# A change to a kernel

A Trainium2 kernel in raw Bass. Each change is traced through the code before it is run; then its result is given, and at the end why.

## The inputs

From the reference program:

~~~python
kernel_name = 'mk_xattn_ffn_d1_seqx_r4_236a9b'
_drawn_inputs = setup_inputs
def setup_inputs(seed: int=0):
    np.random.seed(seed)
    _w = jnp.asarray
    def _rec_inputs():
        import jax
        import jax.numpy as jnp
        _rk = jax.random.key(seed)
        x = -0.0002928 + 1 * jax.random.normal(jax.random.fold_in(_rk, 1), (2, 1024, 256), jnp.float32)
        _lenS = 1024 - jax.random.randint(jax.random.fold_in(_rk, 7), (2,), 0, max(1, 1024 // 4) + 1, jnp.int32)
        _lenS2 = 154 - jax.random.randint(jax.random.fold_in(_rk, 8), (2,), 0, max(1, 154 // 4) + 1, jnp.int32)
        _ctx_1024P = jax.random.normal(jax.random.fold_in(_rk, 11), (2, 16, 256), jnp.float32)
        _ctx_1024c = jax.random.dirichlet(jax.random.fold_in(_rk, 511), 0.3 * jnp.ones((16,), jnp.float32), (2, 154))
        _ctx_1024t = jnp.einsum('bsk,bkd->bsd', _ctx_1024c, _ctx_1024P)
        _ctx_1024t = _ctx_1024t * jax.lax.rsqrt(jnp.mean(jnp.square(_ctx_1024t)) + 1e-12) * 0.953939
        ctx_1024 = 0.000227908 + 0.99994 * (_ctx_1024t + 0.3 * jax.random.normal(jax.random.fold_in(_rk, 611), (2, 154, 256), jnp.float32))
        return (x, ctx_1024)
    x, ctx_1024 = _rec_inputs()
    def _L0_xattn_setup():
        import jax, jax.numpy as jnp
        import numpy as np
        HEADS = 16
        key = jax.random.key(seed)
        ks = jax.random.split(key, 6)
        b, n, m, dim = (2, 512, 128, 256)
        s = dim ** (-0.5)
        return {'x': jax.random.normal(ks[0], (b, n, dim), jnp.float32), 'mem': jax.random.normal(ks[1], (b, m, dim), jnp.float32), 'Wq': jax.random.normal(ks[2], (dim, dim), jnp.float32) * s, 'Wkv': jax.random.normal(ks[3], (dim, 2 * dim), jnp.float32) * s, 'Wout': jax.random.normal(ks[4], (dim, dim), jnp.float32) * s, 'bout': jnp.zeros((dim,), jnp.float32)}
    _L0_xattn_all = _L0_xattn_setup()
    _L0_xattn_in = {k: v for k, v in _L0_xattn_all.items() if k in ('Wq', 'Wkv', 'Wout', 'bout')}
    del _L0_xattn_all
    def _L0_ffn_setup():
        import jax, jax.numpy as jnp
        import numpy as np
        key = jax.random.key(seed)
        k0, k1, k2, k3 = jax.random.split(key, 4)
        B, S, D, F, E = (8, 512, 256, 512, 8)
        x = jax.random.normal(k0, (B, S, D), dtype=jnp.float32)
        Wg = jax.random.normal(k1, (D, E), dtype=jnp.float32) * 0.02
        W1 = jax.random.normal(k2, (E, D, F), dtype=jnp.float32) * 0.02
        W2 = jax.random.normal(k3, (E, F, D), dtype=jnp.float32) * 0.02
        return {'x': x, 'Wg': Wg, 'W1': W1, 'W2': W2}
    _L0_ffn_all = _L0_ffn_setup()
    _L0_ffn_in = {k: v for k, v in _L0_ffn_all.items() if k in ('Wg', 'W1', 'W2')}
    del _L0_ffn_all
    return {'x': x, 'ctx_1024': ctx_1024, 'L0_xattn_Wq': _L0_xattn_in['Wq'], 'L0_xattn_Wkv': _L0_xattn_in['Wkv'], 'L0_xattn_Wout': _L0_xattn_in['Wout'], 'L0_xattn_bout': _L0_xattn_in['bout'], 'L0_ffn_Wg': _L0_ffn_in['Wg'], 'L0_ffn_W1': _L0_ffn_in['W1'], 'L0_ffn_W2': _L0_ffn_in['W2']}
def setup_inputs(seed=0):
    import zlib
    import numpy as np
    out = dict(_drawn_inputs(seed))
    spreads = {'L0_xattn_bout': (0.0, 0.1)}
    factors = {'L0_ffn_Wg': 4.095, 'L0_ffn_W1': 3.907, 'L0_ffn_W2': 3.83}
    for name, (base, spread) in spreads.items():
        noise = np.random.default_rng([zlib.crc32(name.encode()), seed]).standard_normal(out[name].shape)
        drawn = base * np.exp(spread * noise) if base else spread * noise
        out[name] = jnp.asarray(drawn.astype(out[name].dtype))
    for name, factor in factors.items():
        out[name] = (out[name] * factor).astype(out[name].dtype)
    return out
~~~

## The kernel

This version passes the check below. Parts that the changes do not touch are left out, as marked.

~~~python
from contextlib import ExitStack
import concourse.bass as bass
from concourse import mybir
F32 = mybir.dt.float32
BF16 = mybir.dt.bfloat16
I32 = mybir.dt.int32
U32 = mybir.dt.uint32
U16 = mybir.dt.uint16
ALU = mybir.AluOpType
ACT = mybir.ActivationFunctionType
AX = mybir.AxisListType
P = 128
NB = 2
S = 1024
M = 154
D = 256
KT = D // P
H = 16
HD = D // H
NG = 4
GH = H // NG
J = M + S
JT = -(-J // P)
JP = JT * P
QT = S // P
T = NB * S
TT = T // P
E = 8
F = 512
FT = F // P
CAP = T // E
NS = (T + E * (P - 1)) // P + 1
SCALE = float(HD) ** -0.5
EPS = 1e-5
NPROD = 6
# ... lines 36 to 42 stand in the diff
NS = -(-NS // RING) * RING
NS_MOST = (T // P + E // 2) // RING * RING
NOWHERE = 1 << 20
# ... lines 46 to 52 stand in the diff
STEP_TILES = [[0], [5, 6], [4, 7], [3, 8, 9], [1], [2]]
assert sorted(sum(STEP_TILES, [])) == list(range(JT))
STEPS = []
for _tiles in STEP_TILES:
    _col = first_query(_tiles[0]) if len(_tiles) == 1 else 0
    STEPS.append([])
    for _t in _tiles:
        STEPS[-1].append((_t, first_query(_t), _col))
        _col += S - first_query(_t)
# ... lines 62 to 72 left out
def split_at_bank(c0, c1):
    out = []
    while c0 < c1:
        c = min(c1, (c0 // 512 + 1) * 512)
        out.append((c0, c))
        c0 = c
# ... lines 79 to 84 left out
def xattn_ffn(nc, x, ctx, Wq, Wkv, Wout, bout, Wg, W1, W2, out, rows_d, qd, kd, force_shift=False):
    es = ExitStack()
    with es:
        def sb(name, shape, dt=F32):
            return es.enter_context(nc.sbuf_tensor(name, shape, dt))
        def sem(name):
            return es.enter_context(nc.semaphore(name))
        xres = sb("xres", [P, TT, D])
        wts = sb("wts", [P, E * KT * F + E * FT * D])
        w1_sb = wts[:, 0:E * KT * F]
        w2_sb = wts[:, E * KT * F:]
# ... lines 96 to 103 stand in the diff
        c0 += GH * QT
        shift = piece_f[:, c0:c0 + GH * QT].bitcast(BF16).rearrange("p (q h c) -> p q h c", q=QT, h=GH)
        c0 += GH * QT
        shiftT = piece_f[0:2 * GH, c0:c0 + S // 2].bitcast(BF16)
        mid = sb("mid", [P, NB * NG * S])
        xcT = mid[:, 0:NB * KT * JP].rearrange("p (b k n) -> p b k n", b=NB, k=KT)
        oT = mid[:, :].rearrange("p (b g n) -> p b g n", b=NB, g=NG)
        c0 = NB * KT * JP
        bias = mid[:, c0:c0 + D]
# ... lines 113 to 115 left out
        q_st = [sb(f"q_st{i}", [SROWS, GH, S], BF16) for i in range(2)]
        k_st = [sb(f"k_st{i}", [SROWS, GH, JP], BF16) for i in range(2)]
        v_st = [sb(f"v_st{i}", [P, JT, GH, VC]) for i in range(2)]
        flat_t = sb("pbuf", [P, TT * XW])
        flat = flat_t[:, :]
        pbuf = flat[:, 0:2 * GH * S].rearrange("p (a h n) -> p a h n", a=2, h=GH)
        xn = flat[:, 0:TT * D].rearrange("p (t n) -> p t n", t=TT)
        rows = flat[:, :].rearrange("p (t n) -> p t n", t=TT)
        ctx_sb = flat[:, TT * D:TT * D + NB * 2 * D].rearrange("p (b t n) -> p b t n", b=NB, t=2)
        WK0 = TT * D
        c0 = WK0 + NB * 2 * D
        wq_sb = flat[:, c0:c0 + KT * D].rearrange("p (k n) -> p k n", k=KT)
# ... lines 128 to 142 stand in the diff
        ones_b = sb("ones_b", [P, P], BF16)
        seen = sb("seen", [P, P])
        irow = sb("irow", [P, 1], I32)
        ir2 = sb("ir2", [P, 1], I32)
        fcol = sb("fcol", [P, P])
        frow = sb("frow", [P, 4])
        stats = sb("stats", [P, TT, 6])
        mv = sb("mv", [P, TT, 2])
        ve = sb("ve", [P, TT])
        rstd = sb("rstd", [P, TT])
        nt1 = sb("nt1", [P, TT])
# ... lines 154 to 161 stand in the diff
        st_ps = [ps[:, 1024 * i:1024 * i + 1024] for i in range(NST)]
        o_ps = ps[:, 1024 * NST:1024 * NST + 1024]
        x_in = [sem(f"x_in{i}") for i in range(4)]
        qk_out = [sem(f"qk_out{i}") for i in range(NPIECES)]
# ... lines 166 to 174 left out
        ctx_in = sem("ctx_in")
        w_in = sem("w_in")
        w2_small = sem("w2_small")
        bias_in = sem("bias_in")
        ident_made = sem("ident_made")
        iota_made = sem("iota_made")
        st_made = sem("st_made")
        tri_made = sem("tri_made")
        heads_made = sem("heads_made")
        dve_step = sem("dve_step")
        ve_done = sem("ve_done")
        sqrt_done = sem("sqrt_done")
        xn_done = sem("xn_done")
        pad_done = sem("pad_done")
        tr_done = sem("tr_done")
        proj_ready = sem("proj_ready")
        hi_done = sem("hi_done")
        lo_done = sem("lo_done")
        mid_done = sem("mid_done")
# ... lines 194 to 203 stand in the diff
        v_in = sem("v_in")
        biased = sem("biased")
        st_ready = sem("st_ready")
# ... lines 207 to 210 left out
        w1_in = sem("w1_in")
        w2_in = sem("w2_in")
# ... lines 213 to 242 left out
        fh_ready = sem("fh_ready")
        fg_done = sem("fg_done")
        fw_done = sem("fw_done")
# ... lines 246 to 263 stand in the diff
        def work(n):
            a = mid[:, work_at[0]:work_at[0] + n]
            work_at[0] += n
            assert work_at[0] <= NB * NG * S
# ... lines 268 to 281 left out
        def rwork(i, n):
            buf, at = route[i]
# ... lines 284 to 325 left out
        ROUNDS = len(SHIFTS[0]) + len(SHIFTS[1])
        jint = sb("jint", [P, 4], I32)
        digit = sb("digit", [P, ROUNDS, 4])
# ... lines 329 to 333 left out
        warm = sb("warm", [1, 1])
# ... lines 335 to 341 left out
        def _(sp):
            xr = x.rearrange("b (t p) d -> p (b t) d", p=P)
            n = TT // 4
            for i in range(4):
                sp.dma_start(xres[:, i * n:(i + 1) * n, :], xr[:, i * n:(i + 1) * n, :]).then_inc(x_in[i], 16)
                if i == 1:
                    sp.dma_start(wq_sb[:, :, :], Wq.rearrange("(k p) n -> p k n", p=P)).then_inc(w_in, 16)
                    sp.dma_start(wkv_sb[:, :, :], Wkv.rearrange("(k p) n -> p k n", p=P)).then_inc(w_in, 16)
            sp.dma_start(wout_sb[:, :, :], Wout.rearrange("(k p) n -> p k n", p=P)).then_inc(w2_small, 16)
            sp.dma_start(wg_sb[:, :, :], Wg.rearrange("(k p) n -> p k n", p=P)).then_inc(w2_small, 16)
            sp.dma_start(bias[:, :], bout.partition_broadcast(P)).then_inc(bias_in, 16)
            def store_pieces(i0, i1):
                for i in range(i0, i1):
                    kind, b, m, n0, w = JOBS[QK[i]]
                    sp.wait_ge(mid_done, i + 1)
                    sp.wait_ge(low_done, i + 1)
                    dst = (qd if kind == "q" else kd)[b, m, :, :, n0:n0 + w]
                    sp.dma_start(dst.rearrange("c p n -> p c n"), piece[:, i % NPIECES, :, 0:w]).then_inc(qk_out[i % NPIECES], 16)
            def stage(pa, b, m):
                for c in range(NPROD):
                    for st, src, part, w in ((q_st, qd, QPART, S), (k_st, kd, KPART, J)):
# ... lines 363 to 381 stand in the diff
                sp.wait_ge(flag_done, g0 // (2 * KT) + 1)
                fl = sp.value_load(flag[0:1, bass.ds(g0 // (2 * KT), 1)], min_val=0, max_val=1)
                with sp.If(fl > 0):
# ... lines 385 to 403 stand in the diff
                             rows[:, 4 * c:4 * c + 4, :]).then_inc(rows_sent, 16)
            for u in range(RING):
                sp.wait_ge(sent[u], 16 * (NS_MOST // RING))
            sp.wait_ge(texp_done, 2)
            fl = sp.value_load(more[0:1, 0:1], min_val=0, max_val=1)
            with sp.If(fl > 0):
                for u in range(RING):
# ... lines 411 to 418 stand in the diff
                                    base=0, pattern=[[-1, P]], channel_multiplier=1).then_inc(ident_made, 1)
            nc.gpsimd.iota(icol, pattern=[[1, P]], base=0, channel_multiplier=0).then_inc(iota_made, 1)
            nc.gpsimd.iota(irow[:, :], pattern=[[0, 1]], base=0, channel_multiplier=1).then_inc(iota_made, 1)
            nc.gpsimd.iota(jint[:, :], pattern=[[1, 4]], base=0, channel_multiplier=0).then_inc(iota_made, 1)
            nc.gpsimd.iota(tok[:, :], pattern=[[P, TT]], base=1, channel_multiplier=1).then_inc(iota_made, 1)
            nc.gpsimd.iota(slot_no[:, :], pattern=[[P, NS]], base=NOWHERE, channel_multiplier=1).then_inc(iota_made, 1)
# ... lines 425 to 439 stand in the diff
            pool.wait_ge(st_made, made)
            for i in range(2):
                nc.gpsimd.memset(v_st[i][0:J - (JT - 1) * P, JT - 1, :, HD:HD + 1], 1.0).then_inc(st_made, 1)
                made += 1
            pool.wait_ge(st_made, made)
            nc.gpsimd.memset(tri[:, :], 0.0).then_inc(tri_made, 1)
            pool.wait_ge(tri_made, 1)
# ... lines 447 to 455 stand in the diff
                                      v_all[:, bass.ds(b, 1), :, bass.ds(g * (GH * HD), GH * HD)]
# ... lines 457 to 476 stand in the diff
                    pool.wait_ge(pv_done, it * (2 * NSTEP) + NSTEP * (pa + 1) + 2)
                    load_v(pa, (it + 1) // 2, (it + 1) % 2)
            pool.wait_ge(idx_done, 2)
            pool.wait_ge(rows_sent, 16 * (TT // 4))
            pool.wait_ge(ot_ready, TT)
            def take(u, k, at):
                nc.gpsimd.tensor_tensor(take_ix[u][:, :], slot_tok[:, bass.ds(k, 1)], zero1[:, :], ALU.add).then_inc(took, 1)
                pool.wait_ge(took, at)
# ... lines 485 to 507 left out
            at = 2 * NS_MOST - RING
# ... lines 509 to 513 left out
            with pool.If(fl > 0):
                with pool.Fori(NS_MOST // RING, NS // RING) as it:
# ... lines 516 to 519 left out
                        give(u, it * RING + u, it * (2 * RING) + RING + u + 1)
        @blk.scalar
        def _(act):
# ... lines 523 to 542 stand in the diff
                    w, sl = job[4], nqk % NPIECES
# ... lines 544 to 553 stand in the diff
                    c1 = STEPS[s][-1][2] + S - STEPS[s][-1][1]
                    for r in range(GH):
                        act.wait_ge(st_ready, (g0 * NSTEP + s) * GH + r + 1)
                        if r == 0:
# ... lines 558 to 564 stand in the diff
            for t in range(TT + LAG + 1):
                if t >= 1 and t <= TT:
                    act.wait_ge(ont_ready, t)
                    if t >= 3:
                        act.wait_ge(wo_ready, t - 2)
                    nc.scalar.copy(onT_sb[:, (t - 1) % 2, :], bank(2 + (t - 1) % 2)[:, 0:D]).then_inc(ont_done, 1)
                if t >= 2 and (t - 2) % 4 == 3 and t - 2 < TT:
                    c = (t - 2) // 4
                    act.wait_ge(ve2_done, c + 1)
                    nc.scalar.activation(rstd[:, 4 * c:4 * c + 4], ve[:, 4 * c:4 * c + 4], ACT.Sqrt).then_inc(sqrt2_done, 1)
# ... lines 575 to 613 left out
            with act.If(fl > 0):
                with act.Fori(NS_MOST // RING, NS // RING) as it:
# ... lines 616 to 619 left out
        def _(pe):
            pe.sem_inc(exp_done, NST)
# ... lines 622 to 653 stand in the diff
                        last = nc.tensor.transpose(bk[:, k * M + P:k * M + M],
# ... lines 655 to 684 stand in the diff
                    for (a, z) in split_at_bank(c0, c0 + S - q0):
                        last = nc.tensor.matmul(st_ps[(s * GH + r) % NST][:, a:z], k_st[pa][:, r, t * P:(t + 1) * P],
                                                q_st[pa][:, r, q0 + a - c0:q0 + z - c0], start=True, stop=True)
                last.then_inc(st_ready, 1)
# ... lines 689 to 694 stand in the diff
                else:
                    pe.wait_ge(mask_done, g0 * ((NSTEP - 1) * GH) + s * GH)
                for (t, a, z, dc) in pieces:
                    for r in range(GH):
                        last = nc.tensor.matmul(o_ps[32 * r:32 * r + 32, a:z], v_st[pa][:, t, r, :],
                                                pbuf[:, s % 2, r, a + dc:z + dc],
                                                start=(t == 0), stop=(t == STEP_TILES[-1][-1]), skip_group_check=True)
                if half == 1:
                    last.then_inc(pv_done, 1)
            def maxima(pa, g0):
                pe.wait_ge(exp_done, g0 * (NSTEP * GH) + NST)
                i = 0
                for r in range(GH):
                    for qt in range(QT):
                        for (c0, w) in max_pieces(qt):
                            pe.wait_ge(mx_done[pa], (g0 // 2) * (GH * NPIECE) + i + 1)
                            b0 = st_ps[0][:, 512 * (i % 2):512 * (i % 2) + w]
                            last = nc.tensor.matmul(b0, q_st[pa][0:KROWS, r, qt * P:(qt + 1) * P],
                                                    k_st[pa][0:KROWS, r, c0:c0 + w], start=True, stop=True, skip_group_check=True)
                            if c0 + w == M + P * (qt + 1):
                                last = nc.tensor.matmul(b0[:, w - P:w], ident_b[:, :], tri[:, :], start=False, stop=True,
# ... lines 716 to 720 left out
                for qt in range(QT):
                    last = nc.tensor.transpose(bt[:, qt * P:(qt + 1) * P],
# ... lines 723 to 752 left out
            def rows_out(t):
                if t >= 2:
                    pe.wait_ge(on_done, t - 1)
                for g in range(NG):
                    last = nc.tensor.transpose(bank(t % 2)[:, g * P:(g + 1) * P],
                                               oT[:, t // QT, g, (t % QT) * P:(t % QT + 1) * P], ident[:, :])
                last.then_inc(ot_ready, 1)
            def back(t):
# ... lines 761 to 763 left out
                for k in range(KT):
                    last = nc.tensor.transpose(bank(2 + t % 2)[:, k * P:(k + 1) * P], on_sb[:, t % 2, k * P:(k + 1) * P], ident[:, :])
# ... lines 766 to 837 left out
            def ffn_w2(pa, k):
# ... lines 839 to 841 left out
                for kk in range(FT):
                    last = nc.tensor.matmul(bank(6 + pa)[:, 0:D], hT_sb[pa][:, kk * P:(kk + 1) * P],
# ... lines 844 to 869 left out
        def _(v):
            steps = [0]
            def seq(ins):
                steps[0] += 1
                ins.then_inc(dve_step, 1)
                v.wait_ge(dve_step, steps[0])
# ... lines 876 to 887 left out
            def normalise(c, rooted, src, dst, done):
# ... lines 889 to 895 left out
                for t in range(4 * c, 4 * c + 4):
                    nc.vector.tensor_scalar(dst(t), src(t), mv[:, t, 0:1], rstd[:, t:t + 1],
                                            ALU.subtract, ALU.mult).then_inc(done, 1)
            def stats_in(c):
                v.wait_ge(x_in[c], 16)
                for t in range(4 * c, 4 * c + 4):
                    nc.vector.bn_stats(stats[:, t, :], xres[:, t, :]).then_inc(dve_step, 1)
                    steps[0] += 1
                v.wait_ge(dve_step, steps[0])
                for t in range(4 * c, 4 * c + 4):
                    nc.vector.bn_aggr(mv[:, t, :], stats[:, t, :]).then_inc(dve_step, 1)
                    steps[0] += 1
                variances(c, ve_done)
# ... lines 909 to 918 stand in the diff
                    seq(nc.vector.tensor_copy(frow[:, 0:1], irow[:, :]))
                else:
                    seq(nc.vector.tensor_scalar(ic2, icol, val, None, op))
# ... lines 922 to 984 stand in the diff
                i = 0
                for r in range(GH):
                    for qt in range(QT):
                        for j, (c0, w) in enumerate(max_pieces(qt)):
                            v.wait_ge(mx_ready[pa], (g0 // 2) * (GH * NPIECE) + i + 1)
                            nc.vector.reduce_max(mx[:, r, qt, j:j + 1], st_ps[0][:, 512 * (i % 2):512 * (i % 2) + w],
                                                 AX.X).then_inc(mx_done[pa], 1)
                            i += 1
                v.wait_ge(mx_done[pa], (g0 // 2) * (GH * NPIECE) + GH * NPIECE + 2)
                hi = shift[:, :, :, 0].rearrange("p q h -> p h q")
                nc.vector.tensor_reduce(mrow, mx, AX.X, ALU.max, negate=True).then_inc(sh_done[pa], 1)
# ... lines 996 to 998 left out
                nc.vector.tensor_tensor(shift[:, :, :, 1].rearrange("p q h -> p h q"), mrow[:, :, :], hi,
                                        ALU.subtract).then_inc(sh_done[pa], 1)
                v.wait_ge(shT_ready[pa], g0 // 2 + 1)
                nc.vector.tensor_copy(shiftT[:, :], st_ps[0][0:2 * GH, 0:512].bitcast(BF16)).then_inc(shT_ask[pa], 1)
            def masks(g0):
                for s in range(1, NSTEP):
                    for r in range(GH):
                        v.wait_ge(exp_done, (g0 * NSTEP + s) * GH + r + 1 + NST)
                        for (t, q0, c0) in STEPS[s]:
                            w = min(P, S - q0)
                            off = 0
                            if t == 1:
                                w, off = 2 * P - M, M - P
                            a = pbuf[:, s % 2, r, c0:c0 + w]
# ... lines 1013 to 1018 stand in the diff
                    o_ps).then_inc(o_free, 1)
            def group(pa, g0, before_g=None):
                fl = v.value_load(flag[0:1, bass.ds(g0 // (2 * KT), 1)], min_val=0, max_val=1)
                with v.If(fl > 0):
                    take_maxima(pa, g0)
# ... lines 1024 to 1032 stand in the diff
            with v.Fori(0, NG - 1) as it:
                group(1, it * 2 + 1, it * 2)
                group(0, it * 2 + 2, it * 2 + 1)
            group(1, 2 * NG - 1, 2 * NG - 2)
            take_outputs(1, 2 * NG - 1)
            def normalise_heads(t):
                v.wait_ge(ot_ready, t + 1)
                src = bank(t % 2).rearrange("p (g c) -> p g c", c=32)
# ... lines 1041 to 1043 left out
                nc.vector.tensor_tensor(on_sb[:, t % 2, :].rearrange("p (h c) -> p h c", c=HD), src[:, :, 0:HD],
                                        rec[:, t % 2, :, None].broadcast_to([P, H, HD]), ALU.mult).then_inc(on_done, 1)
# ... lines 1046 to 1083 left out
            for half, shifts in enumerate(SHIFTS):
# ... lines 1085 to 1089 left out
                for n, sh in enumerate(shifts):
                    for j in range(1, 4):
                        last = nc.vector.tensor_scalar(r_ge[j - 1], r_key[half], cand[:, j:j + 1], 0.0, ALU.is_ge, ALU.add,
# ... lines 1093 to 1212 left out
        args.append(nc.dram_tensor(name, shape, dtype, kind="Internal").ap())
# ... lines 1214 to 1216 left out
~~~

## The check

Each version is built for the chip and then run in the instruction-level simulator with its race detector on. The run must end, and the outputs must be finite and agree with the reference within bounds. A version can fail by a data race, a semaphore race, a deadlock, NaN or inf, wrong values, a read of memory that it has not written, or a refusal by the build. The simulator fills memory that was never written with NaN and refuses most reads of bytes that still belong to an earlier tile. The race detector takes semaphore waits and drains, with what follows from them, as order. Queue order serves between TensorE's matmuls and transposes, except in the row-tile case below; on another engine it does not order a compute instruction's write after an earlier compute instruction's read, whatever the distance. It also counts as data races, when nothing orders them, two engines on one PSUM bank and 32-partition quadrant, reads included; two matmuls from different row tiles of one tiling mode into one bank and quadrant; and two Pool instructions in which different Q7 cores both read or both write the same 16 partitions, the cores being counted from each operand's start partition. A wait on an engine's compute instruction covers its earlier compute instructions. Most reads of SBUF or PSUM bytes last written under another tensor's name are refused, padding included.

## Change 1, to the kernel above

~~~diff
--- before.py
+++ after.py
@@ -36,7 +36,8 @@
 QPART = [0, 0, 1, 1, 0, 2]
 KPART = [0, 1, 0, 1, 2, 0]
 LAG = 7
-NPIECES = 3
+NPIECES = 10
+NREM = 3
 XW = 2 * D
 RING = 4
 NST = 3
@@ -46,7 +47,7 @@
 KROWS = NPROD * HD
 SROWS = KROWS + 2
 VC = 32
-SAFE = 40.0
+SAFE = 60.0
 NEG = -1.0e30
 def first_query(t):
     return max(0, t * P - M)
@@ -96,8 +97,10 @@
         VN = NB * JT * D
         v_all = wts[:, E * KT * F + E * FT * D - VN:].rearrange("p (b t n) -> p b t n", b=NB, t=JT)
         E_EARLY = (E * FT * D - VN) // (FT * D)
-        piece_f = sb("piece", [P, NPIECES * 3 * 512 // 2])
-        piece = piece_f[:, :].bitcast(BF16).rearrange("p (a c n) -> p a c n", a=NPIECES, c=3)
+        piece = w1_sb[:, 0:NPIECES * 3 * 512 // 2].bitcast(BF16).rearrange("p (a c n) -> p a c n", a=NPIECES, c=3)
+        piece_f = sb("piece_f", [P, 2304])
+        sq = piece_f[:, 0:NREM * 256].bitcast(BF16).rearrange("p (a n) -> p a n", a=NREM)
+        bsum = piece_f[0:1, NREM * 256:NREM * 256 + KT * P]
         mx = piece_f[:, 0:GH * QT * 3].rearrange("p (h q j) -> p h q j", h=GH, q=QT)
         c0 = GH * QT * 3
         mrow = piece_f[:, c0:c0 + GH * QT].rearrange("p (h q) -> p h q", h=GH)
@@ -128,15 +131,13 @@
         c0 += KT * D
         wkv_sb = flat[:, c0:c0 + KT * 2 * D].rearrange("p (k n) -> p k n", k=KT)
         c0 += KT * 2 * D
-        rem = flat[:, c0:c0 + 1024].rearrange("p (a n) -> p a n", a=2)
-        c0 += 1024
-        sq = flat[:, c0:c0 + 512].bitcast(BF16).rearrange("p (a n) -> p a n", a=2)
+        rem = flat[:, c0:c0 + NREM * 512].rearrange("p (a n) -> p a n", a=NREM)
         wout_sb = sb("wout_sb", [P, KT, D])
         wg_sb = sb("wg_sb", [P, KT, E])
         ident = sb("ident", [P, P])
         ident_b = sb("ident_b", [P, P], BF16)
         tri = sb("tri", [P, P], BF16)
-        heads = sb("heads", [P, P], BF16)
+        heads = sb("heads", [P, P])
         same_e = sb("same_e", [P, P], BF16)
         prev_e = sb("prev_e", [P, P], BF16)
         before = sb("before", [P, P], BF16)
@@ -154,8 +155,8 @@
         n2 = sb("n2", [P, 20])
         bnd = sb("bnd", [P, 8])
         flag = sb("flag", [P, NB], I32)
-        bmax = sb("bmax", [P, NB])
-        ball = sb("ball", [P, NB])
+        bpeak = sb("bpeak", [P, NB, KT, 2])
+        zeros_b = sb("zeros_b", [P, P], BF16)
         ps = es.enter_context(nc.psum_tensor("ps", [P, 4096], F32))
         def bank(i):
             return ps[:, 512 * i:512 * i + 512]
@@ -194,10 +195,9 @@
         low_done = sem("low_done")
         vcopy_done = sem("vcopy_done")
         sq_done = sem("sq_done")
-        norm_ready = sem("norm_ready")
+        ones_made = sem("ones_made")
         norm_done = sem("norm_done")
         bound_done = sem("bound_done")
-        all_max = sem("all_max")
         flag_done = sem("flag_done")
         ones_rows = sem("ones_rows")
         rows_sent = sem("rows_sent")
@@ -246,18 +246,30 @@
         fy_ready = sem("fy_ready")
         fy_done = sem("fy_done")
         def jobs_of(b):
-            jobs = [("t", b, q4, k) for q4 in range(2) for k in range(KT)] + [("c", b)]
-            for m in range(KT):
-                jobs += [("q", b, m, n0, 512) for n0 in range(0, S, 512)]
-                jobs += [("k", b, m, n0, min(512, J - n0)) for n0 in range(0, J, 512)]
-            return jobs + [("v", b, t) for t in range(0, JT, 2)]
+            q = [[("q", b, m, n0, 512) for n0 in range(0, S, 512)] for m in range(KT)]
+            k = [[("k", b, m, n0, min(512, J - n0)) for n0 in range(0, J, 512)] for m in range(KT)]
+            v = [("v", b, t) for t in range(0, JT, 2)]
+            flip = [[("t", b, q4, c) for c in range(KT)] for q4 in range(2)]
+            jobs = [("c", b)] + flip[0] + [q[0][0], v[0], k[0][0], v[1]] + flip[1]
+            if b == 0:
+                return jobs + [q[0][1], k[0][1], k[0][2], q[1][0], v[2], q[1][1], v[3], k[1][0], v[4], k[1][1], k[1][2]]
+            return (jobs + [("n", 0), q[0][1], k[0][1], k[0][2], q[1][0], v[2], q[1][1], k[1][0], k[1][1], k[1][2], v[3], v[4]]
+                    + [("n", 1)])
         JOBS = jobs_of(0) + jobs_of(1)
-        NBK = 7
+        NBK = 8
+        def job_bank(jn):
+            return bank((jn - len(JOBS)) % NBK)
+        def flipped(b, end):
+            return b * (1 + 2 * KT) + 1 + (KT * (min(end - M - 1, S - 1) // 512 + 1) if end > M else 0)
         QK = [n for n, j in enumerate(JOBS) if j[0] in "qk"]
         TR = [n for n, j in enumerate(JOBS) if j[0] in "tc"]
         VJ = [n for n, j in enumerate(JOBS) if j[0] == "v"]
         PER_HALF = 5
         PER_B = PER_HALF * KT
+        def n2_col(i):
+            kind, b, m, n0, w = JOBS[QK[i]]
+            return b * PER_B + m * PER_HALF + n0 // 512 + (0 if kind == "q" else S // 512)
+        assert sorted(n2_col(i) for i in range(len(QK))) == list(range(len(QK)))
         def stores(slot, n):
             return len([i for i in range(n) if i % NPIECES == slot])
         work_at = [0]
@@ -363,19 +375,21 @@
                         sp.dma_start(st[pa][c:KROWS:NPROD, :, 0:w],
                                      src[bass.ds(b, 1), bass.ds(m, 1), part[c], GH * HD * pa:GH * HD * (pa + 1), :]
                                      .rearrange("b m (r d) n -> d (b m r) n", d=HD)).then_inc(qk_in[pa], 16)
-            store_pieces(0, PER_B)
-            sp.wait_ge(ones_rows, 2)
+            def weights(es, which, dst, src, landed, k):
+                for e in es:
+                    sp.dma_start(dst[:, e * which:(e + 1) * which].rearrange("p (k n) -> p k n", k=k),
+                                 src[e].rearrange("(k p) n -> p k n", p=P)).then_inc(landed, 16)
+            def first_weights(es):
+                weights(es, KT * F, w1_sb, W1, w1_in, KT)
+            def second_weights(es):
+                weights(es, FT * D, w2_sb, W2, w2_in, FT)
+            store_pieces(0, PER_HALF)
             for i in range(NPIECES):
-                sp.wait_ge(qk_out[i], 16 * stores(i, PER_B))
-            for pa in range(2):
-                stage(pa, 0, 0)
+                sp.wait_ge(qk_out[i], 16 * stores(i, PER_HALF))
+            stage(0, 0, 0)
+            store_pieces(PER_HALF, PER_B)
+            stage(1, 0, 0)
             store_pieces(PER_B, 2 * PER_B)
-            for e in range(E):
-                sp.dma_start(w1_sb[:, e * KT * F:(e + 1) * KT * F].rearrange("p (k n) -> p k n", k=KT),
-                             W1[e].rearrange("(k p) n -> p k n", p=P)).then_inc(w1_in, 16)
-                if e < E_EARLY:
-                    sp.dma_start(w2_sb[:, e * FT * D:(e + 1) * FT * D].rearrange("p (k n) -> p k n", k=FT),
-                                 W2[e].rearrange("(k p) n -> p k n", p=P)).then_inc(w2_in, 16)
             for i in range(NPIECES):
                 sp.wait_ge(qk_out[i], 16 * stores(i, 2 * PER_B))
             def shift_rows(pa, g0):
@@ -385,19 +399,23 @@
                     sp.wait_ge(shT_ask[pa], g0 // 2 + 1)
                     for r in range(GH):
                         sp.dma_start(q_st[pa][KROWS:SROWS, r, :], shiftT[2 * r:2 * r + 2, :]).then_inc(sh_in[pa], 16)
+            sp.wait_ge(lo_done, len(QK))
             shift_rows(0, 0)
-            with sp.Fori(0, NG - 1) as it:
+            first_weights(range(0, 3))
+            for it in range(NG - 1):
                 shift_rows(1, it * 2 + 1)
                 sp.wait_ge(pv_done, it * (2 * NSTEP) + NSTEP + 2)
                 stage(0, (it + 1) // 2, (it + 1) % 2)
+                if it < 2:
+                    first_weights(range(3 + 3 * it, min(6 + 3 * it, E)))
+                else:
+                    second_weights(range(0, E_EARLY))
                 shift_rows(0, it * 2 + 2)
                 sp.wait_ge(pv_done, it * (2 * NSTEP) + 2 * NSTEP + 2)
                 stage(1, (it + 1) // 2, (it + 1) % 2)
             shift_rows(1, 2 * NG - 1)
             sp.wait_ge(v_in, 2 * NG)
-            for e in range(E_EARLY, E):
-                sp.dma_start(w2_sb[:, e * FT * D:(e + 1) * FT * D].rearrange("p (k n) -> p k n", k=FT),
-                             W2[e].rearrange("(k p) n -> p k n", p=P)).then_inc(w2_in, 16)
+            second_weights(range(E_EARLY, E))
             for c in range(TT // 4):
                 sp.wait_ge(xn2_done, 4 * c + 4)
                 sp.dma_start(rows_d.rearrange("(t p) n -> p t n", p=P)[:, 4 * c:4 * c + 4, :],
@@ -411,8 +429,8 @@
                     sp.wait_ge(sent[u], 16 * (NS // RING))
         @blk.gpsimd
         def _(pool):
-            pool.dma_start(ctx_sb[:, :, 0, :], ctx[:, 0:P, :].rearrange("b p d -> p b d")).then_inc(ctx_in, 16)
-            pool.dma_start(ctx_sb[0:M - P, :, 1, :], ctx[:, P:M, :].rearrange("b p d -> p b d")).then_inc(ctx_in, 16)
+            nc.gpsimd.memset(ones_b[:, :], 1.0).then_inc(ones_made, 1)
+            nc.gpsimd.memset(zeros_b[:, :], 0.0).then_inc(ones_made, 1)
             nc.gpsimd.memset(ident[:, :], 0.0).then_inc(ident_made, 1)
             pool.wait_ge(ident_made, 1)
             nc.gpsimd.affine_select(out=ident[:, :], in_=ident[:, :], compare_op=ALU.not_equal, fill=1.0,
@@ -425,15 +443,9 @@
             made = 0
             for i in range(2):
                 nc.gpsimd.memset(v_st[i][:, :, :, :], 0.0).then_inc(st_made, 1)
-                nc.gpsimd.memset(k_st[i][:, :, J:JP].bitcast(F32), 0.0).then_inc(st_made, 1)
+                nc.gpsimd.memset(k_st[i][0:KROWS, :, J:JP].bitcast(F32), 0.0).then_inc(st_made, 1)
                 made += 2
-                pool.wait_ge(st_made, made)
-            for i in range(2):
-                nc.gpsimd.memset(q_st[i][KROWS:SROWS, :, :].rearrange("p h n -> p (h n)").bitcast(F32), 0.0).then_inc(st_made, 1)
-                made += 1
-                pool.wait_ge(st_made, made)
-                nc.gpsimd.memset(k_st[i][KROWS:SROWS, :, 0:J], 1.0).then_inc(ones_rows, 1)
-                pool.wait_ge(ones_rows, i + 1)
+            pool.wait_ge(st_made, made)
             for i in range(2):
                 nc.gpsimd.memset(v_st[i][:, 0:JT - 1, :, HD:HD + 1], 1.0).then_inc(st_made, 1)
                 made += 1
@@ -447,9 +459,6 @@
             nc.gpsimd.affine_select(out=tri[:, :], in_=tri[:, :], compare_op=ALU.is_ge, fill=NEG,
                                     base=0, pattern=[[-1, P]], channel_multiplier=1).then_inc(tri_made, 1)
             nc.gpsimd.memset(zero1[:, :], 0).then_inc(tri_made, 1)
-            def over_partitions(b):
-                pool.wait_ge(bound_done, b + 1)
-                nc.gpsimd.partition_all_reduce(ball[:, b:b + 1], bmax[:, b:b + 1], P, bass.bass_isa.ReduceOp.max).then_inc(all_max, 1)
             def load_v(pa, b, m):
                 g = 2 * m + pa
                 nc.gpsimd.tensor_copy(v_st[pa][:, :, :, 0:HD],
@@ -457,20 +466,17 @@
                                       .rearrange("p b t (h c) -> p (b t) h c", h=GH)).then_inc(v_in, 1)
             for i in range(len(QK)):
                 w = JOBS[QK[i]][4]
-                if i == PER_B:
-                    pool.wait_ge(bias_in, 16)
-                    pool.wait_ge(xn_done, TT)
-                    for t in range(TT):
-                        nc.gpsimd.tensor_tensor(xres[:, t, :], xres[:, t, :], bias, ALU.add).then_inc(biased, 1)
+                if i == PER_B + 1:
                     pool.wait_ge(vcopy_done, len(VJ) // 2)
                     for pa in range(2):
                         load_v(pa, 0, 0)
                 pool.wait_ge(mid_done, i + 1)
-                nc.gpsimd.tensor_tensor(piece[:, i % NPIECES, 2, 0:w], rem[:, i % 2, 0:w],
+                nc.gpsimd.tensor_tensor(piece[:, i % NPIECES, 2, 0:w], rem[:, i % NREM, 0:w],
                                         piece[:, i % NPIECES, 1, 0:w], ALU.subtract).then_inc(low_done, 1)
-                if i == PER_B + 2:
-                    over_partitions(0)
-            over_partitions(1)
+            pool.wait_ge(bias_in, 16)
+            pool.wait_ge(xn_done, TT)
+            for t in range(TT):
+                nc.gpsimd.tensor_tensor(xres[:, t, :], xres[:, t, :], bias, ALU.add).then_inc(biased, 1)
             pool.wait_ge(vcopy_done, len(VJ))
             with pool.Fori(0, NG - 1) as it:
                 for pa in range(2):
@@ -523,20 +529,34 @@
             def root(c):
                 act.wait_ge(ve_done, c + 1)
                 nc.scalar.activation(rstd[:, 4 * c:4 * c + 4], ve[:, 4 * c:4 * c + 4], ACT.Sqrt).then_inc(sqrt_done, 1)
+            act.dma_start(ctx_sb[:, :, 0, :], ctx[:, 0:P, :].rearrange("b p d -> p b d")).then_inc(ctx_in, 16)
+            act.dma_start(ctx_sb[0:M - P, :, 1, :], ctx[:, P:M, :].rearrange("b p d -> p b d")).then_inc(ctx_in, 16)
+            act.wait_ge(ones_made, 2)
+            for i in range(2):
+                act.dma_start(k_st[i][KROWS:SROWS, :, :].rearrange("p h n -> p (h n)").rearrange("p (a n) -> p a n", n=P),
+                              ones_b[0:SROWS - KROWS, None, :].broadcast_to([SROWS - KROWS, GH * JP // P, P])).then_inc(ones_rows, 16)
+                act.dma_start(q_st[i][KROWS:SROWS, :, :].rearrange("p h n -> p (h n)").rearrange("p (a n) -> p a n", n=P),
+                              zeros_b[0:SROWS - KROWS, None, :].broadcast_to([SROWS - KROWS, GH * S // P, P])).then_inc(ones_rows, 16)
             root(0)
-            root(1)
-            nqk = 0
+            nqk = nt = 0
+            part_due = None
+            def middle(i):
+                w = JOBS[QK[i]][4]
+                act.wait_ge(lo_done, i + 1)
+                nc.scalar.copy(piece[:, i % NPIECES, 1, 0:w], rem[:, i % NREM, 0:w]).then_inc(mid_done, 1)
             for jn, job in enumerate(JOBS):
+                if job[0] == "n":
+                    continue
                 act.wait_ge(proj_ready, jn + 1)
-                bk, b = bank(jn % NBK), job[1]
+                bk, b = job_bank(jn), job[1]
                 if job[0] == "t":
                     q4, k = job[2], job[3]
                     nc.scalar.copy(xcT[:, b, k, M + 512 * q4:M + 512 * q4 + 512], bk).then_inc(tr_done, 1)
+                    nt += 1
+                    if nt == KT:
+                        root(1)
                 elif job[0] == "c":
                     nc.scalar.copy(xcT[:, b, :, 0:M], bk[:, 0:KT * M].rearrange("p (k n) -> p k n", k=KT)).then_inc(tr_done, 1)
-                    if b == 0:
-                        root(2)
-                        root(3)
                 elif job[0] == "v":
                     nc.scalar.copy(v_all[:, b, job[2]:job[2] + 2, :], bk.rearrange("p (t n) -> p t n", t=2)).then_inc(vcopy_done, 1)
                 else:
@@ -544,10 +564,21 @@
                     if nqk >= NPIECES:
                         act.wait_ge(qk_out[sl], 16 * (nqk // NPIECES))
                     nc.scalar.copy(piece[:, sl, 0, 0:w], bk[:, 0:w]).then_inc(hi_done, 1)
-                    if nqk >= 2:
-                        act.wait_ge(norm_ready, nqk - 1)
-                    nc.scalar.activation(sq[:, nqk % 2, 0:w], bk[:, 0:w], ACT.Square).then_inc(sq_done, 1)
+                    if nqk >= NREM:
+                        act.wait_ge(norm_done, nqk - NREM + 1)
+                    nc.scalar.activation(sq[:, nqk % NREM, 0:w], bk[:, 0:w], ACT.Square).then_inc(sq_done, 1)
+                if part_due is not None:
+                    middle(part_due)
+                    part_due = None
+                if job[0] in "qk":
+                    part_due = nqk
                     nqk += 1
+                    if nqk == 3:
+                        root(2)
+                    if nqk == 6:
+                        root(3)
+                        nc.scalar.activation(warm[:, :], rstd[0:1, 0:1], ACT.Exp)
+            assert part_due is None
             def exps(g0):
                 for s in range(NSTEP):
                     c0 = STEPS[s][0][2]
@@ -558,7 +589,6 @@
                             act.wait_ge(pv_done, g0 * NSTEP + s + 1)
                         nc.scalar.activation(pbuf[:, s % 2, r, c0:c1], st_ps[(s * GH + r) % NST][:, c0:c1], ACT.Exp,
                                              scale=SCALE).then_inc(exp_done, 1)
-            nc.scalar.activation(warm[:, :], rstd[0:1, 0:1], ACT.Exp)
             with act.Fori(0, NG) as it:
                 for pa in range(2):
                     exps(it * 2 + pa)
@@ -622,32 +652,28 @@
             pe.sem_inc(pv_done, 2)
             pe.sem_inc(fh_ready, 2)
             pe.sem_inc(fy_ready, 2)
-            def norms(i):
-                w = JOBS[QK[i]][4]
-                pe.wait_ge(sq_done, i + 1)
-                if i >= 1:
-                    pe.wait_ge(norm_done, i)
-                nc.tensor.matmul(bank(7)[:, 0:w], heads[:, :], sq[:, i % 2, 0:w], start=True, stop=True).then_inc(norm_ready, 1)
-            normed = 0
+            def free_bank(jn):
+                if jn in VJ:
+                    pe.wait_ge(vcopy_done, VJ.index(jn) + 1)
+                elif jn in TR:
+                    pe.wait_ge(tr_done, TR.index(jn) + 1)
+                elif jn in QK:
+                    pe.wait_ge(lo_done, QK.index(jn) + 1)
+                    pe.wait_ge(sq_done, QK.index(jn) + 1)
+                else:
+                    pe.wait_ge(flag_done, JOBS[jn][1] + 1)
             for jn, job in enumerate(JOBS):
-                prev, b = jn - NBK, job[1]
-                bk = bank(jn % NBK)
-                if prev >= 0:
-                    if prev in VJ:
-                        pe.wait_ge(vcopy_done, VJ.index(prev) + 1)
-                    elif prev in TR:
-                        pe.wait_ge(tr_done, TR.index(prev) + 1)
-                    else:
-                        pe.wait_ge(lo_done, QK.index(prev) + 1)
+                b, bk = job[1], job_bank(jn)
+                if jn >= NBK:
+                    free_bank(jn - NBK)
                 if job[0] == "t":
                     q4, k = job[2], job[3]
-                    if jn == 0:
-                        pe.wait_ge(ident_made, 2)
-                    pe.wait_ge(xn_done, b * QT + 4 * q4 + 4)
                     for i in range(4):
+                        pe.wait_ge(xn_done, b * QT + 4 * q4 + i + 1)
                         last = nc.tensor.transpose(bk[:, i * P:(i + 1) * P],
                                                    xn[:, b * QT + 4 * q4 + i, k * P:(k + 1) * P], ident[:, :])
                 elif job[0] == "c":
+                    pe.wait_ge(ident_made, 2)
                     pe.wait_ge(ctx_in, 32)
                     for k in range(KT):
                         nc.tensor.transpose(bk[:, k * M:k * M + P], ctx_sb[:, b, 0, k * P:(k + 1) * P], ident[:, :])
@@ -655,30 +681,34 @@
                                                    ctx_sb[0:M - P, b, 1, k * P:(k + 1) * P], ident[0:M - P, 0:M - P])
                 elif job[0] == "v":
                     t = job[2]
+                    pe.wait_ge(w_in, 32)
                     pe.wait_ge(pad_done, 1)
+                    pe.wait_ge(tr_done, flipped(b, (t + 2) * P))
                     for i in range(2):
                         for k in range(KT):
                             last = nc.tensor.matmul(bk[:, i * D:(i + 1) * D], xcT[:, b, k, (t + i) * P:(t + i + 1) * P],
                                                     wkv_sb[:, k, D:2 * D], start=(k == 0), stop=(k == KT - 1))
+                elif job[0] == "n":
+                    pe.wait_ge(heads_made, 1)
+                    pe.wait_ge(bound_done, 2 * KT * (b + 1))
+                    for m in range(KT):
+                        for c in range(2):
+                            at = (c * KT + m) * P
+                            last = nc.tensor.matmul(bk[0:1, at:at + P], bpeak[:, b, m, c:c + 1], heads[:, :], start=True, stop=True)
                 else:
                     m, n0, w = job[2:]
+                    c0 = n0 + (M if job[0] == "q" else 0)
                     pe.wait_ge(w_in, 32)
-                    pe.wait_ge(tr_done, len(TR) // 2 * (b + 1))
+                    pe.wait_ge(tr_done, flipped(b, c0 + w))
                     for k in range(KT):
                         w_ap = (wq_sb if job[0] == "q" else wkv_sb)[:, k, m * P:(m + 1) * P]
-                        c0 = n0 + (M if job[0] == "q" else 0)
                         last = nc.tensor.matmul(bk[:, 0:w], w_ap, xcT[:, b, k, c0:c0 + w],
                                                 start=(k == 0), stop=(k == KT - 1))
                 last.then_inc(proj_ready, 1)
-                while normed < len(QK) and QK[normed] <= jn - 2:
-                    if normed == 0:
-                        pe.wait_ge(heads_made, 1)
-                    norms(normed)
-                    normed += 1
-            pe.wait_ge(vcopy_done, len(VJ))
-            pe.wait_ge(lo_done, len(QK))
-            pe.wait_ge(norm_done, len(QK))
+            for jn in range(len(JOBS) - NBK, len(JOBS) - 2):
+                free_bank(jn)
             pe.wait_ge(low_done, len(QK))
+            pe.wait_ge(ones_rows, 16 * 4)
             def scores(pa, s, r, g0):
                 pe.wait_ge(exp_done, (g0 * NSTEP + s) * GH + r + 1)
                 for (t, q0, c0) in STEPS[s]:
@@ -689,6 +719,8 @@
             def values(pa, s, g0, half):
                 pieces = VALUE_PIECES[s][half]
                 if s == 0:
+                    for jn in range(len(JOBS) - 2, len(JOBS)):
+                        free_bank(jn)
                     pe.wait_ge(o_free, g0 + 1)
                     pe.wait_ge(v_in, g0 + 1)
                     pe.wait_ge(exp_done, (g0 * NSTEP + s) * GH + GH + NST)
@@ -909,10 +941,9 @@
             def rows_in(c):
                 normalise(c, sqrt_done, lambda t: xres[:, t, :], lambda t: xn[:, t, :], xn_done)
             stats_in(0)
+            rows_in(0)
             stats_in(1)
-            rows_in(0)
             rows_in(1)
-            v.wait_ge(iota_made, 5)
             def indices(op, val):
                 if op is None:
                     seq(nc.vector.tensor_copy(fcol[:, :], icol))
@@ -922,63 +953,56 @@
                     seq(nc.vector.tensor_scalar(ir2[:, :], irow[:, :], val, None, op))
                     seq(nc.vector.tensor_copy(fcol[:, :], ic2))
                     seq(nc.vector.tensor_copy(frow[:, 0:1], ir2[:, :]))
-            indices(ALU.logical_shift_right, 4)
-            nc.vector.tensor_scalar(heads[:, :], fcol[:, :], frow[:, 0:1], None, ALU.is_equal).then_inc(heads_made, 1)
-            v.wait_ge(heads_made, 1)
-            stats_in(2)
-            stats_in(3)
-            def constants():
+            def head_constants():
+                v.wait_ge(iota_made, 5)
                 v.wait_ge(ident_made, 2)
                 nc.vector.tensor_copy(ident_b[:, :], ident[:, :]).then_inc(pad_done, 1)
+                indices(ALU.logical_shift_right, 4)
+                nc.vector.tensor_scalar(heads[:, :], fcol[:, :], frow[:, 0:1], None, ALU.is_equal).then_inc(heads_made, 1)
+                v.wait_ge(heads_made, 1)
+            def expert_constants():
                 indices(ALU.bitwise_and, E - 1)
                 seq(nc.vector.tensor_scalar(same_e[:, :], fcol[:, :], frow[:, 0:1], None, ALU.is_equal))
                 indices(ALU.logical_shift_right, 3)
                 seq(nc.vector.tensor_scalar(prev_e[:, :], fcol[:, :], frow[:, 0:1], None, ALU.is_gt))
                 seq(nc.vector.tensor_tensor(prev_e[:, :], prev_e[:, :], same_e[:, :], ALU.mult))
+            def order_constants():
                 indices(None, 0)
                 seq(nc.vector.tensor_scalar(before[:, :], fcol[:, :], frow[:, 0:1], None, ALU.is_gt))
                 seq(nc.vector.tensor_scalar(seen[:, :], fcol[:, :], frow[:, 0:1], None, ALU.is_ge))
-                seq(nc.vector.memset(ones_b[:, :], 1.0))
+            def digit_constants():
                 for i, sh in enumerate(SHIFTS[0] + SHIFTS[1]):
-                    seq(nc.vector.tensor_scalar(digit[:, i, :], jint[:, :], float(1 << sh), None, ALU.mult))
-            def norm_max(i):
-                v.wait_ge(norm_ready, i + 1)
-                nc.vector.reduce_max(n2[:, i:i + 1], bank(7)[:, 0:JOBS[QK[i]][4]], AX.X).then_inc(norm_done, 1)
+                    nc.vector.tensor_scalar(digit[:, i, :], jint[:, :], float(1 << sh), None, ALU.mult).then_inc(dve_step, 1)
+                    steps[0] += 1
+                v.wait_ge(dve_step, steps[0])
             def bound(b):
                 v.wait_ge(norm_done, PER_B * (b + 1))
                 for m in range(KT):
                     o = b * PER_B + m * PER_HALF
-                    seq(nc.vector.reduce_max(bnd[:, 0:1], n2[:, o:o + 2], AX.X))
-                    seq(nc.vector.reduce_max(bnd[:, 1:2], n2[:, o + 2:o + PER_HALF], AX.X))
-                    seq(nc.vector.tensor_tensor(bnd[:, 2 + m:3 + m], bnd[:, 0:1], bnd[:, 1:2], ALU.mult))
-                nc.vector.tensor_tensor(bmax[:, b:b + 1], bnd[:, 2:3], bnd[:, 3:4], ALU.max).then_inc(bound_done, 1)
+                    for c, (a, z) in enumerate([(o, o + 2), (o + 2, o + PER_HALF)]):
+                        nc.vector.reduce_max(bpeak[:, b, m, c:c + 1], n2[:, a:z], AX.X).then_inc(bound_done, 1)
             def set_flag(b):
-                v.wait_ge(all_max, b + 1)
+                jn = JOBS.index(("n", b))
+                v.wait_ge(proj_ready, jn + 1)
                 limit = (SAFE / SCALE) ** 2 if not force_shift else -1.0
-                nc.vector.tensor_scalar(flag[:, b:b + 1], ball[:, b:b + 1], limit, None, ALU.is_gt).then_inc(flag_done, 1)
+                seq(nc.vector.tensor_copy(bsum, job_bank(jn)[0:1, 0:KT * P]))
+                seq(nc.vector.tensor_tensor(bsum, bsum, job_bank(jn)[0:1, KT * P:2 * KT * P], ALU.mult))
+                seq(nc.vector.reduce_max(bnd[0:1, 0:1], bsum, AX.X))
+                nc.vector.tensor_scalar(flag[0:1, b:b + 1], bnd[0:1, 0:1], limit, None, ALU.is_gt).then_inc(flag_done, 1)
+            DURING = {1: [lambda: stats_in(2)], 2: [lambda: rows_in(2)], 4: [lambda: stats_in(3)], 5: [lambda: rows_in(3)],
+                      7: [head_constants], PER_B - 1: [lambda: bound(0)], PER_B + 2: [lambda: set_flag(0)],
+                      PER_B + 3: [expert_constants], PER_B + 5: [order_constants], PER_B + 6: [digit_constants]}
             for i in range(len(QK)):
-                if i == 1:
-                    rows_in(2)
-                if i == 3:
-                    rows_in(3)
-                if i == PER_B:
-                    norm_max(i - 1)
-                    bound(0)
-                    constants()
                 kind, b, m, n0, w = JOBS[QK[i]]
                 v.wait_ge(hi_done, i + 1)
+                if i >= NREM:
+                    v.wait_ge(low_done, i - NREM + 1)
+                nc.vector.tensor_tensor(rem[:, i % NREM, 0:w], job_bank(QK[i])[:, 0:w],
+                                        piece[:, i % NPIECES, 0, 0:w], ALU.subtract).then_inc(lo_done, 1)
                 v.wait_ge(sq_done, i + 1)
-                if i >= 2:
-                    v.wait_ge(low_done, i - 1)
-                nc.vector.tensor_tensor(rem[:, i % 2, 0:w], bank(QK[i] % NBK)[:, 0:w],
-                                        piece[:, i % NPIECES, 0, 0:w], ALU.subtract).then_inc(lo_done, 1)
-                v.wait_ge(lo_done, i + 1)
-                nc.vector.tensor_copy(piece[:, i % NPIECES, 1, 0:w], rem[:, i % 2, 0:w]).then_inc(mid_done, 1)
-                if i >= 1 and i != PER_B:
-                    norm_max(i - 1)
-                if i == 2 * PER_B - 2:
-                    set_flag(0)
-            norm_max(len(QK) - 1)
+                nc.vector.reduce_max(n2[:, n2_col(i):n2_col(i) + 1], sq[:, i % NREM, 0:w], AX.X).then_inc(norm_done, 1)
+                for extra in DURING.get(i, []):
+                    extra()
             bound(1)
             set_flag(1)
             def take_maxima(pa, g0):
@@ -1013,6 +1037,7 @@
                             last = nc.vector.scalar_tensor_tensor(a, a, 3.0e38, seen[:, off:off + w], ALU.min, ALU.mult)
                         last.then_inc(mask_done, 1)
             def take_outputs(pa, g0):
+                v.wait_ge(biased, TT)
                 v.wait_ge(pv_done, g0 * NSTEP + NSTEP + 2)
                 nc.vector.tensor_copy(
                     oT[:, bass.ds(g0 // (2 * KT), 1), bass.ds(g0 % (2 * KT), 1), :].rearrange("p b g n -> p (b g n)"),
@@ -1024,9 +1049,6 @@
                 if before_g is not None:
                     take_outputs(1 - pa, before_g)
                 masks(g0)
-            v.wait_ge(biased, TT)
-            for i in range(NPIECES):
-                v.wait_ge(qk_out[i], 16 * stores(i, 2 * PER_B))
             seq(nc.vector.memset(mx, -3.0e38))
             v.wait_ge(flag_done, 2)
             group(0, 0)
~~~

### Trace

1. Hunks in order.
- `NPIECES` 3→10, `NREM` = 3, `SAFE` 40→60.
- `piece` moves into `w1_sb`. `sq` (3 slots) moves into `piece_f`, where `bsum` is new; `piece_f` also holds `mx`, `mrow`, `shift`, `shiftT`. `rem` gets 3 slots.
- `heads` becomes fp32; `bpeak`, `zeros_b`, `ones_made` are new.
- Jobs reordered, "n" jobs added, `NBK` = 8, `job_bank`, `flipped`, `n2_col`.
- SP: staging split, weight loads spread, loop unrolled.
- Pool: constant memsets, bias add moved last.
- ScalarE: ctx and ones/zeros DMAs, `middle`, roots moved.
- TensorE: `free_bank`, per-job waits.
- VectorE: norms from `sq`, new `set_flag`, `qk_out` waits removed, `biased` wait moved.

2. Numbering. Batch 0 has 1+2+4+2+11 = 20 jobs, batch 1 has 9+1+11+1 = 22. The bank is (jn−42)%8. QK = [3,5,9,10,11,12,14,16,18,19,23,25,30,31,32,33,35,36,37,38]. n0 is job 29, n1 is job 41. In batch 0, i = 0..4 are all m=0 pieces.

3. Is DRAM written before staging? `store_pieces(0,5)` uses slots 0..4, `stores(i,5)` = 1 each, wait 16. `stage(0,0,0)` and `stage(1,0,0)` both read only b=0, m=0, so that wait covers both. Later stages follow the waits for 32 on all ten slots. Closed.

4. Is a `piece` slot reused safely? For nqk ≥ 10 ScalarE waits `qk_out[sl]` ≥ 16. That store waited `mid_done` and `low_done`, and `low_done` follows the `lo_done` of the same index. `middle(i)` and Pool's part-2 write come later in that chain. W1 loads overwrite `piece` (7680 fp32 columns) only after all `qk_out` reach 32 and `lo_done` reaches 20.

5. Bank readers. The Trainium skill, "PSUM — Partial Sum Buffer", states that two engines on one bank and quadrant collide, reads included. ScalarE reads `bk` twice per q/k job: the copy (`hi_done`), then
`nc.scalar.activation(sq[:, nqk % NREM, 0:w], bk[:, 0:w], ACT.Square).then_inc(sq_done, 1)`.
The old VectorE code had `v.wait_ge(sq_done, i + 1)` before the subtract. The new order is:
`v.wait_ge(hi_done, i + 1)`, the `low_done` wait, then `nc.vector.tensor_tensor(rem[...], job_bank(QK[i])[:, 0:w], ...)`, and only afterwards `v.wait_ge(sq_done, i + 1)`.

6. Does anything order that subtract against the Square? Take i=0, job 3, bank (3−42)%8 = 1, all 128 partitions.
- VectorE waits `hi_done` ≥ 1, raised by the copy, which precedes the Square on ScalarE. It does not cover the Square.
- The `low_done` wait applies only for i ≥ 3.
- The Square has no wait on `lo_done`; its `norm_done` wait applies only for nqk ≥ 3.
- Earlier VectorE waits (`sqrt_done` ≥ 2) name `root(1)`, issued after job 2, before job 3.

Both reads are released by the same copy and nothing orders them. For i=3, `low_done` ≥ 1 follows `middle(0)`, issued after job 4, so it covers Square 0 and not Square 3. The Square of nqk=3 waits `norm_done` ≥ 1, which covers subtract 0 only. For i=19, `low_done` ≥ 17 follows `middle(16)`, issued after Square 17. Every q/k job has the unordered pair of ScalarE and VectorE reads on one bank, which the check counts as a data race. This is also why `free_bank` gained its own `sq_done` wait: `lo_done` no longer implies it.

7. Is a hang met before job 3? VectorE runs `stats_in(0)`, `rows_in(0)` (needs `root(0)`, issued before the job loop), then `stats_in(1)` raises `ve_done` to 2. ScalarE copies jobs 0, 1, 2 (`xn_done` ≤ 4), then `root(1)`. Job 3 waits `flipped(0, 666)` = 1+2·1 = 3, matching three `tr_done` increments. Job 3 is reached.

8. Later hangs.
- Job 4 waits `pad_done` ≥ 1. `head_constants` raises it only at i=7, but the old code raised it only at i=10 in `constants`, after the v jobs that wait on it, so another increment stands in lines left out.
- `root(2)` at nqk=3 needs `stats_in(2)` at i=1; `rows_in(2)` at i=2 needs `root(2)`, issued after `hi_done` 3. `root(3)` at nqk=6 needs `stats_in(3)` at i=4. Both are met.
- Job 21 needs `xn_done` 12 (i=2); job 27 needs 16 (i=5).
- Job 29 needs `bound_done` 4 at i=9. `set_flag(0)` runs after i=12 (job 30); job 37 waits `flag_done` ≥ 1, and needs nothing from later.
- Pool at i=11 waits `vcopy_done` 5 (job 17).
- `middle(19)` runs after job 39, so the assert holds.
No cycle appears in the printed lines.

9. `flipped` values: k0 piece 1 ends at 1024, (869//512+1)·2+1 = 5. v[1], t=2, ends at 512, giving 3. v[4] ends at 1280, clamped to 1023, giving 5. Batch 1 adds 5. All match the `tr_done` order c, t, t, t, t.

10. `rem` and `sq` rings. The write of `rem` slot i%3 waits `low_done` ≥ i−2, which follows `mid_done` of that index, covering both readers. The Square waits `norm_done` ≥ nqk−2, the reduce of the previous tenant. `rem` ends at 4096+1024+512+1024+1536 = 8192, exactly TT·XW. In `piece_f`, `sq` takes 768 columns and `bsum` 256, and the shift region ends at 96+32+32+512 = 672, inside 2304.

11. `memset(mx)` overwrites `sq` columns 0..95, slot 0, last read by the reduce of i=18. `bound(1)` waits `norm_done` ≥ 20, which follows `sq_done` 20, so reader and writer are covered.

12. New constants. `heads` is read by job 29 after `heads_made`. `bsum` for batch 1 is rewritten after `seq` on the reduce of batch 0. Each `set_flag` instruction takes at most one PSUM input. The "n" matmuls are single start/stop groups on disjoint columns of one bank; cleared bits leave data readable. The ones/zeros DMAs wait `ones_made` ≥ 2, and TensorE waits `ones_rows` ≥ 64 before scores. Pool's `k_st` memset now stops at `KROWS`, so the regions are disjoint.

13. Values. The new bound is a sum over head dimensions of per-dimension maxima, an upper bound on the norms; a set flag selects the shifted path, and exp(60) ≈ 1e26 fits fp32 otherwise. `take_outputs` waits `biased` before overwriting `bias` in `mid`.

14. Space. `piece_f` is 2304 as before (3·3·512/2). Growth is 256 B for `heads`, 256 B for `zeros_b`, a few bytes for `bpeak`. The total cannot be formed from the printed lines.

15. Weighing. No printed line gives a build refusal or a hang ahead of job 3. The first fault is the pair of step 6: ScalarE's Square and VectorE's subtract both read bank 1 with only `hi_done` behind them, on every schedule and again for each of the 20 q/k jobs. The forecast is a data race, a PSUM bank conflict.

Verdict before the run: it fails with a data race (chance of passing: 6 in 100).

### Result

The version failed with a data race.

~~~text
PsumBankConflict: PSUM bank conflict (core 0): DVE READ(ps) and the earlier Activation READ(ps) both use PSUM bank 1, partitions 0-31, and nothing orders them: the earlier instruction is Activation instruction #13 and engine DVE is only synchronized with Activation instructions through #12.
Prior Instruction I-929 : ACT Activation out=[dt.bfloat16@piece_f_set:[[4608, 128], [1, 512]]] in=[dt.float32@ps_set+512:[[4096, 128], [1, 512]], 0, 1, 0] func=ActivationFunctionType.Square  update:S[sq_done]++1
Current Instruction I-5386 : DVE TensorTensor wait:S[hi_done]>=1 out=[dt.float32@pbuf_set+6656:[[8192, 128], [1, 512]]] in=[dt.float32@ps_set+512:[[4096, 128], [1, 512]], dt.bfloat16@wts_set:[[32768, 128], [1, 512]]] op=AluOpType.subtract  update:S[lo_done]++1
~~~

## Trying a fix

Step 6 found this fault: ScalarE's Square is Activation #13, VectorE's subtract waits only `hi_done` >= 1 and is synchronized through #12, and both read bank 1. The repair puts the `sq_done` wait ahead of the subtract, which covers all 20 pairs.

~~~diff
--- before.py
+++ after.py
@@ -996,9 +996,9 @@
                 kind, b, m, n0, w = JOBS[QK[i]]
                 v.wait_ge(hi_done, i + 1)
+                v.wait_ge(sq_done, i + 1)
                 if i >= NREM:
                     v.wait_ge(low_done, i - NREM + 1)
                 nc.vector.tensor_tensor(rem[:, i % NREM, 0:w], job_bank(QK[i])[:, 0:w],
                                         piece[:, i % NPIECES, 0, 0:w], ALU.subtract).then_inc(lo_done, 1)
-                v.wait_ge(sq_done, i + 1)
                 nc.vector.reduce_max(n2[:, n2_col(i):n2_col(i) + 1], sq[:, i % NREM, 0:w], AX.X).then_inc(norm_done, 1)
                 for extra in DURING.get(i, []):
~~~

The subtract now starts after the Square of its own index, and the later reduce keeps that order. No cycle arises: Square i waits only for `norm_done` >= i - 2, raised by the reduce of i - 3, and `middle(i)` follows Square i on ScalarE. No space or count changes. The remaining risk is a second fault behind the first one, in the left-out lines or the many moved waits; a pass is the likelier outcome. Chance of passing: 80 in 100.

The patched version passed the check.

The pass confirms that ordering the subtract behind its own Square clears the only fault the check reported; the patched version was not run on a chip. The patch cures the fault, restoring one moved wait and giving up the overlap of the two reads. In the forecast, "Square i waits only for `norm_done`" is too narrow: ahead of it ScalarE also waits `proj_ready`, `ve_done`, the `lo_done` of earlier pieces and, from nqk = 10, `qk_out`; none of these makes a cycle.

## Why change 1 failed

The Trainium skill, "PSUM — Partial Sum Buffer", states the rule: two engines on one bank and quadrant collide, reads included. Before the change, the `sq_done` wait stood ahead of the `ALU.subtract` and protected the bank. The page reports an error status and mostly wrong data for colliding readers on trn2, so on a chip the results would be at risk whenever the reads overlap (not run).

The trace in hindsight. Steps 5 and 6 decided it, and they hold. Step 8 rested on left-out lines: it inferred an unseen `pad_done` increment ahead of job 4. Step 14 left the space total unformed. The failing run settles the space, since the build was accepted. It reports the fault at job 3's readers, so it does not settle job 4's `pad_done`; the pass of the patched version does, since the patch alters neither `pad_done` nor any allocation. That pass supports steps 3, 4 and 9 to 12 for the simulator's check only. The trace named no second fault, and none showed.

To carry over. When a semaphore wait is moved below an instruction that reads or writes PSUM, list every other engine's access, read or write, to the same bank and quadrant, and check that the remaining waits still order each of them before or after that instruction, directly or through other waits. A wait on an engine's earlier instruction does not cover its next read of the same bank.
